# A change to a kernel

A Trainium2 kernel in Tile for eight cores. Each change is traced through the code before it is run; then its result is given, and at the end why.

## The inputs

From the reference program:

~~~python
kernel_name = 'mk_seq_preln_d2_jaxref_r8_d79041'
~~~

The reference program's inputs, by name, type and shape, before any split over the cores:

~~~text
L0_attn_x: bfloat16 [1, 2048, 128]
L0_attn_Wq: bfloat16 [128, 128]
L0_attn_Wk: bfloat16 [128, 128]
L0_attn_Wv: bfloat16 [128, 128]
L0_attn_Wo: bfloat16 [128, 128]
L0_ffn_router_w: bfloat16 [8, 128]
L0_ffn_gate_w: bfloat16 [8, 352, 128]
L0_ffn_up_w: bfloat16 [8, 352, 128]
L0_ffn_down_w: bfloat16 [8, 128, 352]
L1_attn_w_qkv: bfloat16 [128, 3072]
L1_attn_w_conv: bfloat16 [16, 1, 13, 1]
L1_attn_w_fc: bfloat16 [1024, 128]
L1_attn_b_fc: bfloat16 [128]
L1_ffn_gate_w: bfloat16 [8, 128]
L1_ffn_wg: bfloat16 [8, 64, 128]
L1_ffn_wu: bfloat16 [8, 64, 128]
L1_ffn_wd: bfloat16 [8, 128, 64]
L1_ffn_sg: bfloat16 [64, 128]
L1_ffn_su: bfloat16 [64, 128]
L1_ffn_sd: bfloat16 [128, 64]
~~~

## The kernel

This version passes the check below. Parts that the changes do not touch are left out, as marked.

~~~python
import numpy as np
import ml_dtypes
import concourse.bass as bass
from concourse import mybir
BF = mybir.dt.bfloat16
FH = mybir.dt.float16
F32 = mybir.dt.float32
ACT = mybir.ActivationFunctionType
ALU = mybir.AluOpType
AX = mybir.AxisListType
LNEXP = "natural_log_exp_and_others"
GROUPS = [list(range(8))]
CORES = ("core_a", "core_b", "hbm")
NEG = -30000.0
def input_shard_spec():
    return {
        "L0_ffn_gate_w": (CORES, None, None),
        "L0_ffn_up_w": (CORES, None, None),
        "L0_ffn_down_w": (CORES, None, None),
        "L1_attn_w_fc": (CORES, None),
        "L1_ffn_wg": (CORES, None, None),
        "L1_ffn_wu": (CORES, None, None),
        "L1_ffn_wd": (CORES, None, None),
    }
def _slopes():
    return np.power(2.0, -8.0 * np.linspace(0.0, 1.0, 16)).astype(np.float32)
def _tables():
# ... lines 28 to 31 left out
    kc[..., 5] = 1.0
    pos = (128 * np.arange(3)[None, :] + np.arange(128)[:, None] - 192).astype(np.float32)
    al = -pos[:, :, None] * sl[None, None, :]
    hi = al.astype(b).astype(np.float32)
    mid = (al - hi).astype(b).astype(np.float32)
    lo = (al - hi - mid).astype(b).astype(np.float32)
    kc[..., 1], kc[..., 2], kc[..., 3] = hi, mid, lo
    i = np.arange(128)
    a, j = i[:, None] % 32, np.arange(32)[None, :]
    msk = np.concatenate([np.where(j >= a, 0.0, NEG), np.where(j < a, 0.0, NEG)], axis=1)
    k, q = i[:, None], i[None, :]
    tri = np.concatenate([np.where(k >= q, 0.0, NEG), np.where(k < q, 0.0, NEG)], axis=1)
    win = np.concatenate([np.where(k >= q, 2.0, 0.0), np.where(k < q, 2.0, 0.0)], axis=1)
    cb = np.concatenate([kc.reshape(128, 384), msk, tri], axis=1)
    selm = np.zeros((128, 2, 16), np.float32)
    for r in range(6):
# ... lines 48 to 52 left out
    for p in range(8):
        vt[p, 64 * (p % 2) : 64 * (p % 2) + 64, 2] = 1.0
    vt[7, :, 1] = NEG
    rs = np.zeros((8, 16, 2, 128), np.float32)
    for p in range(8):
        for m in range(128):
            r, row = m // 16, m % 16
            if r == p - 1 and 6 <= row < 12:
                rs[p, row, 0, m] = 1.0
            if r == p + 1 and row < 6:
                rs[p, row, 1, m] = 1.0
    ch = np.concatenate([win, selm.reshape(128, 32)], axis=1)
    return cb, ch, vt, rs.reshape(8, 16, 256)
def kernel(tc, ins, outs):
    nc = tc.nc
    out = outs[0]
    V, S, G, T = nc.vector, nc.scalar, nc.gpsimd, nc.tensor
# ... lines 70 to 74 left out
    vpad = nc.dram_tensor("vpad_scratch", [2368], FH)
    ET = mybir.EngineType
    with tc.sbuf_pool(name="sb", bufs=1) as sb, tc.psum_pool(name="ps", bufs=1) as pp, tc.manual_schedule(
        engines={ET.PE, ET.Activation, ET.DVE, ET.Pool}
    ):
        def ps(shape, dt=F32, tag="ps", bufs=6, name="pst"):
            return pp.tile(shape, dt, tag=tag, bufs=bufs, name=name)
        def acc(shape, dt=F32, name="acc"):
            return pp.tile(shape, dt, tag="acc", bufs=2, name=name)
        def st(shape, dt, name):
            return sb.tile(shape, dt, name=name)
        def rt(shape, dt, tag, bufs):
            return sb.tile(shape, dt, name=tag, tag=tag, bufs=bufs)
        def mm(o, l, r, start=True, stop=True):
            T.matmul(o, lhsT=l, rhs=r, start=start, stop=stop, skip_group_check=True)
        pid = nc.sync.partition_id()
        x3 = st([128, 3, 128], BF, "x3")
        xin = ins["L0_attn_x"]
        wl0 = st([128, 4, 128], BF, "wl0")
        for i, n in enumerate(("Wq", "Wk", "Wv")):
            S.dma_start(out=wl0[:, i, :], in_=ins["L0_attn_" + n][:, :])
        cb = st([128, 704], BF, "cb")
        S.dma_start(out=cb[:], in_=cb_d[:, :])
        nc.sync.dma_start(out=x3[:, 0:2, :], in_=xin[0, bass.ds(pid * 256, 256), :].rearrange("(t p) c -> p t c", p=128))
        nc.sync.dma_start(out=x3[:, 2, :], in_=xin[0, bass.ds((pid * 256 + 256) % 2048, 128), :])
        kconst = cb[:, 0:384].rearrange("p (c h e) -> p c h e", c=3, h=16)
        msk64 = cb[:, 384:448].rearrange("p (a b) -> p a b", a=2)
# ... lines 102 to 114 left out
        vt = st([128, 3], F32, "vt")
        nc.sync.dma_start(out=vt[:], in_=vt_d[bass.ds(pid, 1), :, :].rearrange("o p t -> (o p) t"))
        nc.sync.dma_start(out=wl0[:, 3, :], in_=ins["L0_attn_Wo"][:, :])
        qkvw = st([128, 3, 128], BF, "qkvw")
        nc.sync.dma_start(
            out=qkvw[:],
            in_=ins["L1_attn_w_qkv"][:, :].rearrange("c (t n) -> c t n", t=3)[:, :, bass.ds(pid * 128, 128)],
        )
        wfc = st([128, 128], BF, "wfc")
# ... lines 124 to 136 left out
        rselh = st([16, 256], FH, "rselh")
        nc.sync.dma_start(out=rselh[:], in_=rs_d[bass.ds(pid, 1), :, :].rearrange("o p t -> (o p) t"))
        bfc = st([128, 128], BF, "bfc")
        nc.sync.dma_start(out=bfc[:], in_=ins["L1_attn_b_fc"][:].unsqueeze(0).broadcast_to((128, 128)))
        S.preload_act_table_set(LNEXP)
        identf = st([128, 128], F32, "identf")
        G.memset(identf[:], 1.0)
        G.affine_select(out=identf[:], in_=identf[:], pattern=[[1, 128]], compare_op=ALU.is_equal, fill=0.0, base=0, channel_multiplier=-1)
        ident = st([128, 128], BF, "ident")
        V.tensor_copy(ident[:], identf[:])
        zer = st([128, 512], BF, "zer")
        V.memset(zer[:], 0.0)
        cen_t = st([128, 128], BF, "cen")
        V.tensor_scalar(cen_t[:], identf[:], -1.0 / 128, None, op0=ALU.add)
        cen = cen_t[:]
        identh = st([128, 128], FH, "identh")
        V.tensor_copy(identh[:], identf[:])
        mT = st([128, 256], BF, "mT")
        V.memset(mT[:], 0.0)
# ... lines 156 to 160 left out
        qp = qk[:, :, 0:16, :]
        kp = qk[:, :, 16:32, :]
        V.memset(qk[:, 0:2, 0:16, 24:32], 0.0)
        V.memset(qk[:, 0:2, 0:16, 25:29], 1.0)
        vaug = st([128, 3, 16, 17], FH, "vaug")
        V.memset(vaug[:, :, :, 16:17], 1.0)
        ones32 = st([128, 64], F32, "ones32")
        V.memset(ones32[:], 1.0)
        i13 = st([64, 64], F32, "i13")
        V.tensor_scalar(i13[:], identf[0:64, 0:64], 3.25, None, op0=ALU.mult)
        blk4 = st([128, 4], F32, "blk4")
        for hh in range(4):
            G.memset(blk4[32 * hh : 32 * hh + 32, :], 0.0)
            G.memset(blk4[32 * hh : 32 * hh + 32, hh : hh + 1], 1.0)
        abd = st([64, 64], F32, "abd")
        V.memset(abd[:], 0.0)
        xna = st([128, 2, 132], FH, "xna")
        V.memset(xna[:, :, 128:132], 1.0)
        vz = st([1, 128], FH, "vz")
        V.memset(vz[:], 0.0)
# ... lines 181 to 185 left out
        for t in range(13):
            if t == 6:
                G.tensor_scalar(vph[:, t : t + 1], wcv[:, 12 - t : 13 - t], 1.0, None, op0=ALU.add)
            else:
                G.tensor_copy(vph[:, t : t + 1], wcv[:, 12 - t : 13 - t])
        nc.sync.dma_start(out=vpad[0:127].unsqueeze(0), in_=vz[0:1, 0:127])
        nc.sync.dma_start(out=vpad[127:2367].rearrange("(h n) -> h n", h=16), in_=vph[:, 0:140])
        band = st([128, 16, 140], FH, "band")
        vsrc = bass.AP(tensor=vpad[:].tensor, offset=0, ap=[[1, 128], [1, 2240]])
        nc.sync.dma_start(out=band[:].rearrange("p h n -> p (h n)"), in_=vsrc)
        jrev = st([128, 128], FH, "jrev")
        G.memset(jrev[:], 1.0)
        G.affine_select(out=jrev[:], in_=jrev[:], pattern=[[1, 128]], compare_op=ALU.is_equal, fill=0.0, base=-127, channel_multiplier=1)
# ... lines 199 to 201 left out
        G.affine_select(out=sel0[:], in_=sel0[:], pattern=[[1, 8], [0, 128]], compare_op=ALU.is_equal, fill=0.0, base=0, channel_multiplier=-1)
        wa = st([128, 8, 1088], BF, "wa")
        wb_own = st([128, 512], FH, "wb_own")
        wb = st([128, 8, 512], FH, "wb")
        wc_own = st([128, 256], BF, "wc_own")
        wc = st([128, 8, 256], BF, "wc")
        xe_own = st([128, 16], FH, "xe_own")
        xT = st([128, 8, 16], FH, "xT")
        a2a_own = st([64, 8, 130], F32, "a2a_own")
        a2a = st([64, 8, 130], F32, "a2a")
        g_own = st([128, 128], FH, "g_own")
        gall = st([128, 8, 128], FH, "gall")
        y_own = [st([128, 128], BF, f"y_own{c}") for c in range(2)]
        yall = [st([128, 8, 128], BF, f"yall{c}") for c in range(2)]
        with tc.collective(
            replica_groups=GROUPS,
            shared_outs=[wa[:], wb[:], wc[:], xT[:], a2a[:], gall[:], yall[0][:], yall[1][:]],
            sems=8,
        ) as cc:
            def allgather(k, dst, src):
                inc = cc.remote_dma_broadcast_einops(dst[:], src[:], remote_sem=cc.sems[k], repeat="R p f -> S p R f")
                cc.wait_inc(cc.sems[k], inc, acquire=[dst[:]])
            def run(tasks):
                for t in tasks:
                    t()
            def warm(n, t=None):
                w_ = ps([128, 512], name="warm") if t is None else t
                w2 = w_[:] if len(w_.shape) == 2 else w_[:].rearrange("p a b -> p (a b)")
                for _ in range(n):
                    mm(w2, ident[:, 0 : w_.shape[0]], zer[:, 0 : w2.shape[1]])
            qkvT = st([128, 3, 128], BF, "qkvT")
            fown = st([128, 2, 128], FH, "fown")
            shT = st([128, 2, 128], BF, "shT")
            rwT = st([128, 16], F32, "rwT")
            rwb = st([128, 16], BF, "rwb")
            wr0 = st([128, 8], F32, "wr0")
            xTf = st([128, 256], F32, "xTf")
            woT = st([128, 128], F32, "woT")
            th = st([128, 16, 12], FH, "th")
            bt = {}
            def b_gu_t(t, n):
                tp = ps([128, 352], BF, name="tp")
                for j in range(4):
                    T.transpose(tp[:, 88 * j : 88 * j + 88], t[:, j, :], ident[0:88, 0:88])
                bt[n] = tp
            def b_gu_c(n, o):
                S.copy(wa_own[:, o : o + 352], bt[n][:])
            def b_down_t():
                tp = ps([128, 3, 128], BF, name="tp")
                for j in range(3):
                    m = 96 if j == 2 else 128
                    T.transpose(tp[0:m, j, :], down_own[:, 128 * j : 128 * j + m], ident[:])
                bt["d"] = tp
            def b_down_c():
                tp = bt["d"]
                S.copy(wa_own[:, 704:960], tp[:, 0:2, :].rearrange("p a b -> p (a b)"))
                S.copy(wa_own[0:96, 960:1088], tp[0:96, 2, :])
                allgather(0, wa, wa_own)
            def b_qkvT():
                tp = ps([128, 4, 128], BF, name="tp")
                for i in range(3):
                    T.transpose(tp[:, i, :], qkvw[:, i, :], ident[:])
                T.transpose(tp[:, 3, :], wl0[:, 3, :], ident[:])
                S.copy(qkvT[:], tp[:, 0:3, :])
                S.copy(woT[:], tp[:, 3, :])
            def b_m():
                for hp in range(2):
                    m_ps = ps([128, 256], name="m_ps")
                    r = slice(64 * hp, 64 * hp + 64)
                    mm(m_ps[:, 0:128], qkvT[r, 0, :], qkvT[r, 1, :], start=True)
                    mm(m_ps[:, 128:256], qkvT[r, 1, :], qkvT[r, 0, :], start=False)
                    S.activation(wb_own[:, 256 * hp : 256 * hp + 256], m_ps[:], ACT.Copy, scale=0.125)
                allgather(1, wb, wb_own)
            def b_f():
                for hp in range(2):
                    f_ps = ps([128, 128], name="f_ps")
                    r = slice(64 * hp, 64 * hp + 64)
                    mm(f_ps[:], qkvT[r, 2, :], wfc[r, :])
                    S.copy(fown[:, hp, :], f_ps[:])
            def b_wc():
                tp = ps([128, 4, 128], BF, name="tp")
                T.transpose(tp[:, 0, :], f1w[:], ident[:])
                T.transpose(tp[:, 1, :], shw[:], ident[:])
                T.transpose(tp[0:64, 2, :], wds[:, 0, :], ident[:])
                T.transpose(tp[64:128, 2, :], wds[:, 0, :], ident[:])
                T.transpose(tp[0:64, 3, :], wds[:, 1, :], ident[:])
                f1T = st([128, 256], BF, "f1T")
                S.copy(f1T[:], tp[:, 0:2, :].rearrange("p a b -> p (a b)"))
                S.copy(wc_own[:, 128:256], tp[:, 2, :])
                S.copy(shT[0:64, 1, :], tp[0:64, 3, :])
                bt["f1T"] = f1T
            def b_wc2():
                f1T = bt["f1T"]
                c_ps = ps([128, 256], name="cen_ps")
                mm(c_ps[:], cen, f1T[:])
                S.copy(wc_own[:, 0:128], c_ps[:, 0:128])
                S.copy(shT[:, 0, :], c_ps[:, 128:256])
                allgather(2, wc, wc_own)
            def b_rw():
                tp = ps([128, 16], BF, name="tp")
                T.transpose(tp[:], rw[:], ident[0:16, 0:16])
                S.copy(rwb[:], tp[:])
            def b_rw2():
                c_ps = ps([128, 16], name="rw_ps")
                mm(c_ps[:], cen, rwb[:])
                S.copy(rwT[:], c_ps[:])
                o_ps = ps([128, 8], name="wr_ps")
                mm(o_ps[:], wof[:], rwT[:, 0:8])
                S.copy(wr0[:], o_ps[:])
                S.copy(xTf[:], xTb[:, 0:2, :].rearrange("p a b -> p (a b)"))
            def b_th():
                th_ps = ps([128, 16, 12], name="th_ps")
                mm(th_ps[:, :, 0:6], rselh[:, 0:128], band[0:16, :, 128:134])
                mm(th_ps[:, :, 6:12], rselh[:, 128:256], band[0:16, :, 122:128])
                S.copy(th[:], th_ps[:])
            def ln_stats(a, name):
                mv = st([128, 2], F32, name + "_mv")
                bs = st([128, 6], F32, name + "_bs")
                V.bn_stats(bs[:], a)
                V.bn_aggr(mv[:], bs[:])
                ve = st([128, 1], F32, name + "_ve")
                V.tensor_scalar(ve[:], mv[:, 1:2], 1e-5, None, op0=ALU.add)
                rstd = st([128, 1], F32, name + "_rstd")
                G.tensor_tensor(rstd[:], ve[:], mhalf[:], op=ALU.pow)
                return mv, rstd
            warm(6)
            G.tensor_copy(wof[:], wl0[:, 3, :])
            w_ps = ps([128, 384], BF, name="w_ps")
# ... lines 330 to 342 left out
            wcl = st([128, 384], BF, "wcl")
            V.tensor_tensor(wcl[:], wc_ps[:], wch[:], op=ALU.subtract)
            mv0 = st([128, 3, 2], F32, "mv0")
            for c in range(3):
# ... lines 347 to 349 left out
            thr = st([128, 3], F32, "thr")
            V.tensor_scalar(thr[:], mv0[:, :, 1], 1e-5, 1e-12, op0=ALU.add, op1=ALU.mult)
            V.tensor_scalar(qk[:, 2, 16:32, 28], qk[:, 2, 16:32, 24], vt[:, 1:2], None, op0=ALU.mult)
            r_pss = []
            for c in range(3):
# ... lines 355 to 363 left out
            def tr4(src, dst, eng):
                tp = ps([128, 4, 128], BF, name="tp")
                for g in range(4):
                    T.transpose(tp[:, g, :], src[:, 4 * g : 4 * g + 4, :], ident[:])
                (S.copy if eng is S else V.tensor_copy)(dst, tp[:])
# ... lines 369 to 404 left out
            mts = {}
            def max_mm(c, g2, hp):
                tiles = mts[c, g2, hp] = []
                for hh in (2 * hp, 2 * hp + 1):
# ... lines 409 to 412 left out
                for gi in range(2):
                    g = 2 * g2 + gi
                    for I in range(4):
                        for hh, s_ps in tiles:
# ... lines 417 to 421 left out
                            )
            def max_red(c, g2, hp):
                for hh, s_ps in mts[c, g2, hp]:
                    h0 = 8 * g2 + hh
                    V.tensor_reduce(nm[:, c, h0 : h0 + 5 : 4], s_ps[:], axis=AX.X, op=ALU.max, negate=True)
            def max_fin(c):
                V.tensor_copy(qp[:, c, :, 24], nm[:, c, :])
                V.tensor_tensor(qp[:, c, :, 29], nm[:, c, :], qp[:, c, :, 24], op=ALU.subtract)
            o_pss = [acc([128, 16, 17], name=f"o_ps{c}") for c in range(2)]
            pend = []
            def st_pair(c, g2, hp, engs=None):
                tiles = []
                late = g2 == 1 or hp == 1
# ... lines 435 to 462 left out
            def pv(n):
                for _ in range(n):
                    c, g2, hh, pT = pend.pop(0)
                    for gi in range(2):
                        h = 4 * (2 * g2 + gi) + hh
                        for seg in range(2):
                            mm(o_pss[c][:, h, :], pT[:, gi, seg, :], vaug[:, c + seg, h, :], start=c not in seen, stop=True)
                            seen.add(c)
# ... lines 471 to 576 left out
            def gmm(i):
                c, units, m = work[i]
                g_ps = ps([128, 4, 128], name="g_ps")
                for k, (e, j) in enumerate(units):
                    mm(g_ps[0:m, k, :], wa[:, e, 128 * j : 128 * j + m], xb[:, c, :], start=(k == 0))
                sg = rt([128, 4, 128], BF, "sg", 4)
                S.activation(sg[0:m], g_ps[0:m], ACT.Silu)
                gs[i] = sg
            def umm(i):
                c, units, m = work[i]
                u_ps = ps([128, 4, 128], name="u_ps")
                for k, (e, j) in enumerate(units):
                    mm(u_ps[0:m, k, :], wa[:, e, 352 + 128 * j : 352 + 128 * j + m], xm[:, c, e, :], start=(k == 0))
                hb = rt([128, 4, 128], BF, "hb", 5)
                V.tensor_tensor(hb[0:m], u_ps[0:m], gs[i][0:m], op=ALU.mult)
                hbs[i] = hb
            def down(i):
                c, units, m = work[i]
                if i % 6 == 0:
                    y_pss.append(acc([128, 128], name="y_ps"))
                for k, (e, j) in enumerate(units):
                    mm(
                        y_pss[c][:], hbs[i][0:m, k, :], wa[0:m, e, 704 + 128 * j : 832 + 128 * j],
                        start=(i % 6 == 0 and k == 0), stop=(i % 6 == 5 and k == 3),
                    )
            def xmask(c, e4):
                b_ps = ps([128, 4, 128], name="b_ps")
                for k in range(4):
                    mm(b_ps[:, k, :], sel0[:, 4 * e4 + k, :], mT[:, 128 * c : 128 * c + 128], start=(k == 0))
                S.copy(xmm[:, c, 4 * e4 : 4 * e4 + 4, :], b_ps[:])
            def xmul(c, e4):
                v_ = slice(4 * e4, 4 * e4 + 4)
                V.tensor_tensor(xm[:, c, v_, :], xmm[:, c, v_, :], xb[:, c, :].unsqueeze(1).broadcast_to((128, 4, 128)), op=ALU.mult)
# ... lines 610 to 642 left out
            def post2a(c):
                V.tensor_tensor(x2[:, c, :], y_pss[c][:], x1[:, c, :], op=ALU.add)
                sts.append(ln_stats(x2[:, c, :], f"l1{c}"))
            def post2b(c):
                mv, rstd = sts[c]
                V.tensor_scalar(xna[:, c, 0:128], x2[:, c, :], mv[:, 0:1], rstd[:], op0=ALU.subtract, op1=ALU.mult)
# ... lines 649 to 664 left out
            e_ps = ps([128, 16], name="e_ps")
            wt = acc([128, 512], name="wt")
            warm(6, wt)
            mm(e_ps[:], xna[:, 0, 0:128], selm[:, 0:16], start=True, stop=False)
            mm(e_ps[:], xna[:, 1, 0:128], selm[:, 16:32], start=False, stop=True)
            V.tensor_copy(xe_own[:], e_ps[:])
            allgather(3, xT, xe_own)
            G.tensor_tensor(x2b[:], x2[:], bfc[:].unsqueeze(1).broadcast_to((128, 2, 128)), op=ALU.add)
            xt_ps = ps([128, 2, 128], FH, name="xt_ps")
            xr_ps = ps([128, 2, 128], name="xr_ps")
            for c in range(2):
                T.transpose(xt_ps[:, c, :], xna[:, c, 0:128], identh[:])
                mm(xr_ps[:, c, :], xna[:, c, 0:128], jrev[:])
            S.copy(xnT[:], xt_ps[:].rearrange("p a b -> p (a b)"))
            S.copy(xrT[:], xr_ps[:])
            warm(4, wt)
            xl = xT[:, :, 12:16]
            ko_ps = ps([128, 2, 32], name="ko_ps")
            for hp in range(2):
                mm(ko_ps[:, hp, :], wb_own[:, 256 * hp + 128 : 256 * hp + 256], xl)
            xlc = st([128, 32], FH, "xlc")
            V.tensor_copy(xlc[:].rearrange("p (a b) -> p a b", a=8), xl)
            ko = st([128, 2, 32], FH, "ko")
            S.copy(ko[:], ko_ps[:])
            k_pss = [ps([128, 8, 32], name=f"k_ps{i}") for i in range(2)]
            q_ps = ps([128, 16, 32], name="q_ps")
            for h in range(16):
                b = 256 * (h % 2)
                mm(k_pss[h // 8][:, h % 8, :], wb[:, h // 2, b + 128 : b + 256], xl)
            KT = st([128, 16, 32], FH, "KT")
# ... lines 695 to 699 left out
            QT = st([128, 512], FH, "QT")
            S.copy(QT[:], q_ps[:].rearrange("p a b -> p (a b)"))
            KTf = KT[:].rearrange("p a b -> p (a b)")
            s2o = ps([64, 32], name="s2o")
            for hp in range(2):
                mm(s2o[32 * hp : 32 * hp + 32, :], xlc[:], ko[:, hp, :])
            s2 = ps([128, 4, 32], name="s2")
            for hh in range(4):
                mm(s2[32 * hh : 32 * hh + 32, :, :], xlc[:], KT[:].rearrange("p (g a) k -> p g a k", a=4)[:, :, hh, :])
            a1 = st([128, 3, 16, 32], FH, "a1")
            acT = st([128, 4, 256], FH, "acT")
            s1s, t1s, d1s = {}, {}, {}
            def s1_mm(c):
                s1 = ps([128, 16, 32], name="s1")
                lhs = xrT[:, c, :] if c < 2 else xT[:].rearrange("p a b -> p (a b)")
                mm(s1[:].rearrange("p a b -> p (a b)"), lhs, KTf)
                s1s[c] = s1
            def s1_max(c):
                m1 = st([128, 16], F32, f"m1_{c}")
                V.tensor_reduce(m1[:], s1s[c][:], axis=AX.X, op=ALU.max)
                d1s[c] = m1
            def s1_sub(c):
                t1 = st([128, 16, 32], F32, f"t1_{c}")
                V.tensor_tensor(t1[:], s1s[c][:], d1s[c][:].unsqueeze(2).broadcast_to((128, 16, 32)), op=ALU.subtract)
                t1s[c] = t1
            def s1_exp(c):
                S.activation(t1s[c][:], t1s[c][:], ACT.Exp)
            def s1_sum(c):
                d1_ = st([128, 16], F32, f"d1c_{c}")
                V.tensor_reduce(d1_[:], t1s[c][:], axis=AX.X, op=ALU.add)
                V.reciprocal(d1_[:], d1_[:])
                G.tensor_tensor(a1[:, c], t1s[c][:], d1_[:].unsqueeze(2).broadcast_to((128, 16, 32)), op=ALU.mult)
            nm3 = st([128, 4], F32, "nm3")
            p3 = st([128, 4, 256], FH, "p3")
            p3T = st([128, 2, 512], FH, "p3T")
            s3s = []
            def s3_mm():
                for g2 in range(2):
                    s3 = ps([128, 2, 256], name="s3")
                    for k in range(2):
                        g = 2 * g2 + k
                        mm(s3[:, k, :], QT[:, 128 * g : 128 * g + 128], xnT[:])
                    s3s.append(s3)
            def s3_max(g2):
                V.tensor_reduce(nm3[:, 2 * g2 : 2 * g2 + 2], s3s[g2][:], axis=AX.X, op=ALU.max, negate=True)
                for k in range(2):
                    g = 2 * g2 + k
                    S.activation(p3[:, g, :], s3s[g2][:, k, :], ACT.Exp, bias=nm3[:, g : g + 1])
            def s3_tr(c):
                tp = ps([128, 4, 128], FH, name="tp")
                for g in range(4):
                    T.transpose(tp[:, g, :], p3[:, g, 128 * c : 128 * c + 128], identh[:])
                S.copy(p3T[:, c, :], tp[:].rearrange("p a b -> p (a b)"))
            def s3_u(lo, hi):
                u3 = ps([64, 3, 130], name="u3")
                for s_ in range(lo, hi):
                    for c in range(2):
                        mm(u3[:, s_ - lo, 0:129], p3T[:, c, 64 * s_ : 64 * s_ + 64], xna[:, c, 0:129], start=(c == 0), stop=(c == 1))
                S.copy(a2a_own[:, lo:hi, 0:129], u3[:, 0 : hi - lo, 0:129])
            def s3_send():
                mm_ps = ps([64, 4, 2], name="mm_ps")
                mm(mm_ps[:, :, 0], identf[:, 0:64], nm3[:])
                mm(mm_ps[:, :, 1], identf[:, 64:128], nm3[:])
                V.tensor_copy(a2a_own[:, :, 129], mm_ps[:].rearrange("p a b -> p (a b)"))
                inc = cc.remote_dma_broadcast_einops(a2a[:], a2a_own[:], remote_sem=cc.sems[4], rearrange="R p S f -> S p R f")
                cc.wait_inc(cc.sems[4], inc, acquire=[a2a[:]])
            s3_mm()
            s1_mm(0)
            m2 = st([128, 4], F32, "m2")
            V.tensor_reduce(m2[:], s2[:], axis=AX.X, op=ALU.max)
            e2t = st([128, 4, 32], F32, "e2t")
            V.tensor_tensor(e2t[:], s2[:], m2[:].unsqueeze(2).broadcast_to((128, 4, 32)), op=ALU.subtract)
            S.activation(e2t[:], e2t[:], ACT.Exp)
            nmo = st([64, 1], F32, "nmo")
            V.tensor_reduce(nmo[:], s2o[:], axis=AX.X, op=ALU.max, negate=True)
            eo = st([64, 32], F32, "eo")
            so = st([64, 1], F32, "so")
            S.activation(eo[:], s2o[:], ACT.Exp, bias=nmo[:], accum_out=so[:])
            s3_max(0)
            sm2 = st([128, 4], F32, "sm2")
            V.tensor_reduce(sm2[:], e2t[:], axis=AX.X, op=ALU.add)
            V.reciprocal(sm2[:], sm2[:])
            V.tensor_tensor(e2t[:], e2t[:], sm2[:].unsqueeze(2).broadcast_to((128, 4, 32)), op=ALU.mult)
            warm(3, wt)
            cs_ps = ps([128, 4], name="cs_ps")
            mm(cs_ps[:], e2t[:].rearrange("p a b -> p (a b)"), blk4[:])
            ro = st([64, 1], F32, "ro")
            V.reciprocal(ro[:], so[:])
            for hp in range(2):
                r = slice(32 * hp, 32 * hp + 32)
                V.tensor_scalar(abd[r, r], eo[r, :], ro[r, 0:1], None, op0=ALU.mult)
            at_ps = ps([64, 64], name="at_ps")
            T.transpose(at_ps[:], abd[:], identf[0:64, 0:64])
            cm = st([128, 1], F32, "cm")
            V.tensor_reduce(cm[:], cs_ps[:], axis=AX.X, op=ALU.max)
            dg = st([128, 128], F32, "dg")
            V.tensor_scalar(dg[:], identf[:], cm[:], None, op0=ALU.mult)
            cb_ps = ps([64, 128], name="cb_ps")
            warm(3, wt)
            mm(cb_ps[:], ones32[:], dg[:])
            atb = st([64, 64], F32, "atb")
            S.copy(atb[:], at_ps[:])
            s3_max(1)
            y0_ps = ps([64, 64], name="y0_ps")
            mm(y0_ps[:], atb[:], atb[:])
            cmax = st([64, 1], F32, "cmax")
            V.tensor_reduce(cmax[:], cb_ps[:], axis=AX.X, op=ALU.max)
            cinv = st([64, 1], F32, "cinv")
            V.reciprocal(cinv[:], cmax[:])
            fin = {}
            def pinv():
                cols = 128
                X = st([64, 128], F32, "X0")
                V.tensor_scalar(X[:, 0:64], y0_ps[:], cinv[:, 0:1], -4.0, op0=ALU.mult, op1=ALU.mult)
                V.tensor_scalar(X[:, 64:128], abd[:], cinv[:, 0:1], None, op0=ALU.mult)
                for it in range(6):
                    lo = 64 if it == 5 else 0
                    q_ps = ps([64, 128], name="q_ps")
                    warm(1 if it else 3, wt)
                    mm(q_ps[:], X[:, 0:64], X[:])
                    W2 = st([64, 64], F32, f"W2_{it}")
                    V.tensor_scalar(W2[:], q_ps[:, 0:64], 1.0 / 256, None, op0=ALU.mult)
                    B = st([64, 128], F32, f"B_{it}")
                    V.scalar_tensor_tensor(B[:, lo:], in0=X[:, lo:], scalar=28.0, in1=q_ps[:, lo:], op0=ALU.mult, op1=ALU.add)
                    t_ps = ps([64, 128], name="t_ps")
                    warm(1, wt)
                    mm(t_ps[:, lo:], W2[:], B[:, lo:])
                    D = st([64, 128], F32, f"D_{it}")
                    V.scalar_tensor_tensor(D[:, lo:], in0=X[:, lo:], scalar=52.0 / 15, in1=q_ps[:, lo:], op0=ALU.mult, op1=ALU.add)
                    yield
                    Xn = st([64, 128], F32, f"X_{it + 1}")
                    V.scalar_tensor_tensor(Xn[:, lo:], in0=D[:, lo:], scalar=15.0 / 16, in1=t_ps[:, lo:], op0=ALU.mult, op1=ALU.add)
                    X = Xn
                    yield
                fin["Zt"] = X[:, 64:128]
            c_pss = []
            def conv_main(g2):
                c_ps = ps([128, 2, 256], name="c_ps")
                c_pss.append(c_ps)
                for gi in range(2):
                    for hh in range(4):
                        h = 4 * (2 * g2 + gi) + hh
                        o_ = c_ps[32 * hh : 32 * hh + 32, gi, :]
                        mm(o_[:, 0:134], a1[:, 0, h, :], band[:, h, 6:140], start=(gi == 0), stop=False)
                        mm(o_[:, 122:256], a1[:, 1, h, :], band[:, h, 0:134], start=False, stop=False)
            def conv_halo(g2):
                for gi in range(2):
                    for hh in range(4):
                        h = 4 * (2 * g2 + gi) + hh
                        o_ = c_pss[g2][32 * hh : 32 * hh + 32, gi, :]
                        mm(o_[:, 0:6], a1[:, 2, h, :], th[:, h, 0:6], start=False, stop=False)
                        mm(o_[:, 250:256], a1[:, 2, h, :], th[:, h, 6:12], start=False, stop=(gi == 1))
                S.copy(acT[:, 2 * g2 : 2 * g2 + 2, :], c_pss[g2][:])
            un = st([64, 128], F32, "un")
            wr = st([64, 8], F32, "wr")
            def comb_w():
                mx = st([64, 1], F32, "mx")
                V.tensor_reduce(mx[:], a2a[:, :, 129], axis=AX.X, op=ALU.min)
                S.activation(wr[:], a2a[:, :, 129], ACT.Exp, bias=mx[:], scale=-1.0)
            dw = st([64, 8, 64], F32, "dw")
            def comb_d():
                V.tensor_tensor(dw[:], identf[0:64, 0:64].unsqueeze(1).broadcast_to((64, 8, 64)), wr[:].unsqueeze(2).broadcast_to((64, 8, 64)), op=ALU.mult)
            def comb():
                uc = ps([64, 129], name="uc")
                for r_ in range(8):
                    mm(uc[:], dw[:, r_, :], a2a[:, r_, 0:129], start=(r_ == 0), stop=(r_ == 7))
                rl = st([64, 1], F32, "rl")
                V.reciprocal(rl[:], uc[:, 128:129])
                V.tensor_scalar(un[:], uc[:, 0:128], rl[:, 0:1], None, op0=ALU.mult)
            L = lambda f, *a: (lambda: f(*a))
            bg = [
                [L(s3_tr, 0), L(s3_tr, 1)],
                [L(s1_max, 0)],
                [L(s3_u, 0, 3), L(s1_mm, 1)],
                [L(s1_sub, 0), L(s3_u, 3, 6)],
                [L(s3_u, 6, 8), s3_send, L(s1_exp, 0)],
                [L(s1_max, 1)],
                [L(s1_mm, 2)],
                [L(s1_sub, 1), L(s1_exp, 1)],
                [L(s1_sum, 0)],
                [L(s1_max, 2)],
                [L(s1_sum, 1), comb_w, comb_d, comb],
            ]
            for k_, _ in enumerate(pinv()):
                if k_ < len(bg):
                    run(bg[k_])
            Zt = fin["Zt"]
            zu_ps = ps([128, 64], name="zu_ps")
            mm(zu_ps[:], un[:], Zt)
            zu = st([128, 64], FH, "zu")
            V.tensor_copy(zu[:], zu_ps[:])
            g_ps = ps([128, 128], name="g_ps2")
            for k in range(4):
                hp = k % 2
                mm(g_ps[32 * k : 32 * k + 32, :], zu[:, 32 * hp : 32 * hp + 32], fown[:, hp, :])
            V.tensor_scalar(g_own[:], g_ps[:], vt[:, 2:3], None, op0=ALU.mult)
            allgather(5, gall, g_own)
            s1_sub(2)
            s1_exp(2)
            S.preload_act_table(ACT.Silu)
            s1_sum(2)
            conv_main(0)
            conv_main(1)
            conv_halo(0)
            conv_halo(1)
            xx3 = st([128, 2, 128], F32, "xx3")
            xf3 = st([128, 2, 128], F32, "xf3")
            xb3 = st([128, 2, 128], BF, "xb3")
            xxT = acc([128, 256], name="xxT")
            for c in range(2):
                mm(xxT[:, 128 * c : 128 * c + 128], x2b[:, c, :], identf[:], start=(c == 0), stop=False)
            sts = []
            yas = []
            for c in range(2):
                ya_ps = ps([128, 128], name="ya_ps")
                for r_ in range(8):
                    mm(ya_ps[:], acT[:, r_ // 2, 128 * c : 128 * c + 128], gall[:, r_, :], start=(r_ == 0), stop=(r_ == 7))
                yas.append(ya_ps)
            for r_ in range(8):
                mm(xxT[:], gall[:, r_, :], acT[:, r_ // 2, :], start=False, stop=(r_ == 7))
            for c in range(2):
                V.tensor_tensor(xx3[:, c, :], yas[c][:], x2b[:, c, :], op=ALU.add)
                sts.append(ln_stats(xx3[:, c, :], f"ln4{c}"))
            V.tensor_copy(xb3[:], xxT[:].rearrange("p (a b) -> p a b", a=2))
            V.tensor_copy(xf3[:], xxT[:].rearrange("p (a b) -> p a b", a=2))
            l3_ps = ps([128, 2, 8], name="l3_ps")
            for c in range(2):
# ... lines 927 to 929 left out
            for c in range(2):
                g_ = ps([128, 8, 64], name="g_")
                mm(g_[:], xb3[:, c, :], wc[:, :, 0:64])
                gps.append(g_)
            for c in range(2):
                u_ = ps([128, 8, 64], name="u_")
                mm(u_[:], xb3[:, c, :], wc[:, :, 64:128])
                ups.append(u_)
                mm(sh_ps[:, c, :], xb3[:, c, :], shT[:, 0, :], start=(c == 0))
            lm3 = st([128, 2], F32, "lm3")
            V.tensor_reduce(lm3[:], l3_ps[:], axis=AX.X, op=ALU.max)
            dl = st([128, 2, 8], F32, "dl")
            V.tensor_tensor(dl[:], l3_ps[:], lm3[:].unsqueeze(2).broadcast_to((128, 2, 8)), op=ALU.subtract)
            hr = st([128, 2], F32, "hr")
            th3 = st([128, 2, 8], F32, "th3")
# ... lines 945 to 996 left out
~~~

## The check

Each version is built for the chip and then run in the instruction-level simulator with its race detector on. The run must end, and the outputs must be finite and agree with the reference within bounds. A version can fail by a data race, a semaphore race, a deadlock, NaN or inf, wrong values, a read of memory that it has not written, or a refusal by the build. The simulator fills memory that was never written with NaN and refuses most reads of bytes that still belong to an earlier tile. Tile gives a tile its slot at its first write; tiles of one tag take their slots in the order in which the code first writes them, while other ready work may be reordered; a deadlock over slots is found when the kernel is built.

## Change 1, to the kernel above

~~~diff
--- before.py
+++ after.py
@@ -56,10 +56,10 @@
     rs = np.zeros((8, 16, 2, 128), np.float32)
     for p in range(8):
         for m in range(128):
-            r, row = m // 16, m % 16
-            if r == p - 1 and 6 <= row < 12:
+            side, row = (m % 32) // 16, m % 16
+            if side == 0 and p > 0 and 6 <= row < 12:
                 rs[p, row, 0, m] = 1.0
-            if r == p + 1 and row < 6:
+            if side == 1 and p < 7 and row < 6:
                 rs[p, row, 1, m] = 1.0
     ch = np.concatenate([win, selm.reshape(128, 32)], axis=1)
     return cb, ch, vt, rs.reshape(8, 16, 256)
@@ -88,6 +88,7 @@
         def mm(o, l, r, start=True, stop=True):
             T.matmul(o, lhsT=l, rhs=r, start=start, stop=stop, skip_group_check=True)
         pid = nc.sync.partition_id()
+        pidg = G.partition_id()
         x3 = st([128, 3, 128], BF, "x3")
         xin = ins["L0_attn_x"]
         wl0 = st([128, 4, 128], BF, "wl0")
@@ -164,14 +165,8 @@
         V.memset(qk[:, 0:2, 0:16, 25:29], 1.0)
         vaug = st([128, 3, 16, 17], FH, "vaug")
         V.memset(vaug[:, :, :, 16:17], 1.0)
-        ones32 = st([128, 64], F32, "ones32")
-        V.memset(ones32[:], 1.0)
-        i13 = st([64, 64], F32, "i13")
-        V.tensor_scalar(i13[:], identf[0:64, 0:64], 3.25, None, op0=ALU.mult)
-        blk4 = st([128, 4], F32, "blk4")
-        for hh in range(4):
-            G.memset(blk4[32 * hh : 32 * hh + 32, :], 0.0)
-            G.memset(blk4[32 * hh : 32 * hh + 32, hh : hh + 1], 1.0)
+        onesh = st([128, 64], FH, "onesh")
+        V.memset(onesh[:], 1.0)
         abd = st([64, 64], F32, "abd")
         V.memset(abd[:], 0.0)
         xna = st([128, 2, 132], FH, "xna")
@@ -207,8 +202,9 @@
         wc = st([128, 8, 256], BF, "wc")
         xe_own = st([128, 16], FH, "xe_own")
         xT = st([128, 8, 16], FH, "xT")
-        a2a_own = st([64, 8, 130], F32, "a2a_own")
-        a2a = st([64, 8, 130], F32, "a2a")
+        a2a_own = st([64, 8, 66], F32, "a2a_own")
+        a2a = st([64, 8, 66], F32, "a2a")
+        a2a_oh, a2a_h = a2a_own[:].bitcast(FH), a2a[:].bitcast(FH)
         g_own = st([128, 128], FH, "g_own")
         gall = st([128, 8, 128], FH, "gall")
         y_own = [st([128, 128], BF, f"y_own{c}") for c in range(2)]
@@ -684,6 +680,9 @@
                 mm(ko_ps[:, hp, :], wb_own[:, 256 * hp + 128 : 256 * hp + 256], xl)
             xlc = st([128, 32], FH, "xlc")
             V.tensor_copy(xlc[:].rearrange("p (a b) -> p a b", a=8), xl)
+            xh = st([128, 2, 16], FH, "xh")
+            G.tensor_copy(xh[:, 0:1, :], xT[:, bass.ds((pidg + 7) % 8, 1), :])
+            G.tensor_copy(xh[:, 1:2, :], xT[:, bass.ds((pidg + 1) % 8, 1), :])
             ko = st([128, 2, 32], FH, "ko")
             S.copy(ko[:], ko_ps[:])
             k_pss = [ps([128, 8, 32], name=f"k_ps{i}") for i in range(2)]
@@ -706,13 +705,12 @@
             s2 = ps([128, 4, 32], name="s2")
             for hh in range(4):
                 mm(s2[32 * hh : 32 * hh + 32, :, :], xlc[:], KT[:].rearrange("p (g a) k -> p g a k", a=4)[:, :, hh, :])
-            a1 = st([128, 3, 16, 32], FH, "a1")
+            a1 = st([128, 2, 16, 32], FH, "a1")
             acT = st([128, 4, 256], FH, "acT")
             s1s, t1s, d1s = {}, {}, {}
             def s1_mm(c):
                 s1 = ps([128, 16, 32], name="s1")
-                lhs = xrT[:, c, :] if c < 2 else xT[:].rearrange("p a b -> p (a b)")
-                mm(s1[:].rearrange("p a b -> p (a b)"), lhs, KTf)
+                mm(s1[:].rearrange("p a b -> p (a b)"), xrT[:, c, :], KTf)
                 s1s[c] = s1
             def s1_max(c):
                 m1 = st([128, 16], F32, f"m1_{c}")
@@ -729,6 +727,23 @@
                 V.tensor_reduce(d1_[:], t1s[c][:], axis=AX.X, op=ALU.add)
                 V.reciprocal(d1_[:], d1_[:])
                 G.tensor_tensor(a1[:, c], t1s[c][:], d1_[:].unsqueeze(2).broadcast_to((128, 16, 32)), op=ALU.mult)
+            th1 = st([128, 4, 32], F32, "th1")
+            a1h = st([128, 4, 32], FH, "a1h")
+            def sh_mm():
+                s1 = ps([128, 4, 32], name="s1h")
+                for g in range(4):
+                    mm(s1[32 * g : 32 * g + 32].rearrange("p a b -> p (a b)"), xh[:].rearrange("p a b -> p (a b)"), KTf[:, 128 * g : 128 * g + 128])
+                s1s[2] = s1
+            def sh_max():
+                m1 = st([128, 4], F32, "m1_2")
+                V.tensor_reduce(m1[:], s1s[2][:], axis=AX.X, op=ALU.max)
+                V.tensor_tensor(th1[:], s1s[2][:], m1[:].unsqueeze(2).broadcast_to((128, 4, 32)), op=ALU.subtract)
+                S.activation(th1[:], th1[:], ACT.Exp)
+            def sh_sum():
+                d1_ = st([128, 4], F32, "d1c_2")
+                V.tensor_reduce(d1_[:], th1[:], axis=AX.X, op=ALU.add)
+                V.reciprocal(d1_[:], d1_[:])
+                G.tensor_tensor(a1h[:], th1[:], d1_[:].unsqueeze(2).broadcast_to((128, 4, 32)), op=ALU.mult)
             nm3 = st([128, 4], F32, "nm3")
             p3 = st([128, 4, 256], FH, "p3")
             p3T = st([128, 2, 512], FH, "p3T")
@@ -754,13 +769,14 @@
                 u3 = ps([64, 3, 130], name="u3")
                 for s_ in range(lo, hi):
                     for c in range(2):
-                        mm(u3[:, s_ - lo, 0:129], p3T[:, c, 64 * s_ : 64 * s_ + 64], xna[:, c, 0:129], start=(c == 0), stop=(c == 1))
-                S.copy(a2a_own[:, lo:hi, 0:129], u3[:, 0 : hi - lo, 0:129])
-            def s3_send():
+                        mm(u3[:, s_ - lo, :], p3T[:, c, 64 * s_ : 64 * s_ + 64], xna[:, c, 0:130], start=(c == 0), stop=(c == 1))
+                S.copy(a2a_oh[:, lo:hi, 0:130], u3[:, 0 : hi - lo, :])
+            def s3_mx():
                 mm_ps = ps([64, 4, 2], name="mm_ps")
                 mm(mm_ps[:, :, 0], identf[:, 0:64], nm3[:])
                 mm(mm_ps[:, :, 1], identf[:, 64:128], nm3[:])
-                V.tensor_copy(a2a_own[:, :, 129], mm_ps[:].rearrange("p a b -> p (a b)"))
+                S.copy(a2a_own[:, :, 65], mm_ps[:].rearrange("p a b -> p (a b)"))
+            def s3_send():
                 inc = cc.remote_dma_broadcast_einops(a2a[:], a2a_own[:], remote_sem=cc.sems[4], rearrange="R p S f -> S p R f")
                 cc.wait_inc(cc.sems[4], inc, acquire=[a2a[:]])
             s3_mm()
@@ -768,6 +784,7 @@
             m2 = st([128, 4], F32, "m2")
             V.tensor_reduce(m2[:], s2[:], axis=AX.X, op=ALU.max)
             e2t = st([128, 4, 32], F32, "e2t")
+            e2h = st([128, 4, 32], FH, "e2h")
             V.tensor_tensor(e2t[:], s2[:], m2[:].unsqueeze(2).broadcast_to((128, 4, 32)), op=ALU.subtract)
             S.activation(e2t[:], e2t[:], ACT.Exp)
             nmo = st([64, 1], F32, "nmo")
@@ -775,54 +792,45 @@
             eo = st([64, 32], F32, "eo")
             so = st([64, 1], F32, "so")
             S.activation(eo[:], s2o[:], ACT.Exp, bias=nmo[:], accum_out=so[:])
-            s3_max(0)
             sm2 = st([128, 4], F32, "sm2")
             V.tensor_reduce(sm2[:], e2t[:], axis=AX.X, op=ALU.add)
             V.reciprocal(sm2[:], sm2[:])
-            V.tensor_tensor(e2t[:], e2t[:], sm2[:].unsqueeze(2).broadcast_to((128, 4, 32)), op=ALU.mult)
-            warm(3, wt)
-            cs_ps = ps([128, 4], name="cs_ps")
-            mm(cs_ps[:], e2t[:].rearrange("p a b -> p (a b)"), blk4[:])
+            V.tensor_tensor(e2h[:], e2t[:], sm2[:].unsqueeze(2).broadcast_to((128, 4, 32)), op=ALU.mult)
             ro = st([64, 1], F32, "ro")
             V.reciprocal(ro[:], so[:])
+            cs_ps = ps([64, 4, 128], name="cs_ps")
+            for hh in range(4):
+                mm(cs_ps[:, hh, :], onesh[32 * hh : 32 * hh + 32, :], e2h[32 * hh : 32 * hh + 32].rearrange("p a b -> p (a b)"), start=True)
             for hp in range(2):
                 r = slice(32 * hp, 32 * hp + 32)
                 V.tensor_scalar(abd[r, r], eo[r, :], ro[r, 0:1], None, op0=ALU.mult)
             at_ps = ps([64, 64], name="at_ps")
             T.transpose(at_ps[:], abd[:], identf[0:64, 0:64])
-            cm = st([128, 1], F32, "cm")
-            V.tensor_reduce(cm[:], cs_ps[:], axis=AX.X, op=ALU.max)
-            dg = st([128, 128], F32, "dg")
-            V.tensor_scalar(dg[:], identf[:], cm[:], None, op0=ALU.mult)
-            cb_ps = ps([64, 128], name="cb_ps")
-            warm(3, wt)
-            mm(cb_ps[:], ones32[:], dg[:])
+            cmax = st([64, 1], F32, "cmax")
+            V.tensor_reduce(cmax[:], cs_ps[:], axis=AX.XY, op=ALU.max)
+            cinv = st([64, 1], F32, "cinv")
+            V.reciprocal(cinv[:], cmax[:])
             atb = st([64, 64], F32, "atb")
-            S.copy(atb[:], at_ps[:])
-            s3_max(1)
+            V.tensor_copy(atb[:], at_ps[:])
             y0_ps = ps([64, 64], name="y0_ps")
             mm(y0_ps[:], atb[:], atb[:])
-            cmax = st([64, 1], F32, "cmax")
-            V.tensor_reduce(cmax[:], cb_ps[:], axis=AX.X, op=ALU.max)
-            cinv = st([64, 1], F32, "cinv")
-            V.reciprocal(cinv[:], cmax[:])
+            s3_max(0)
+            s3_max(1)
             fin = {}
             def pinv():
-                cols = 128
                 X = st([64, 128], F32, "X0")
+                V.tensor_scalar(X[:, 64:128], abd[:], cinv[:, 0:1], None, op0=ALU.mult)
                 V.tensor_scalar(X[:, 0:64], y0_ps[:], cinv[:, 0:1], -4.0, op0=ALU.mult, op1=ALU.mult)
-                V.tensor_scalar(X[:, 64:128], abd[:], cinv[:, 0:1], None, op0=ALU.mult)
                 for it in range(6):
                     lo = 64 if it == 5 else 0
                     q_ps = ps([64, 128], name="q_ps")
-                    warm(1 if it else 3, wt)
                     mm(q_ps[:], X[:, 0:64], X[:])
+                    yield
                     W2 = st([64, 64], F32, f"W2_{it}")
                     V.tensor_scalar(W2[:], q_ps[:, 0:64], 1.0 / 256, None, op0=ALU.mult)
                     B = st([64, 128], F32, f"B_{it}")
                     V.scalar_tensor_tensor(B[:, lo:], in0=X[:, lo:], scalar=28.0, in1=q_ps[:, lo:], op0=ALU.mult, op1=ALU.add)
                     t_ps = ps([64, 128], name="t_ps")
-                    warm(1, wt)
                     mm(t_ps[:, lo:], W2[:], B[:, lo:])
                     D = st([64, 128], F32, f"D_{it}")
                     V.scalar_tensor_tensor(D[:, lo:], in0=X[:, lo:], scalar=52.0 / 15, in1=q_ps[:, lo:], op0=ALU.mult, op1=ALU.add)
@@ -847,45 +855,45 @@
                     for hh in range(4):
                         h = 4 * (2 * g2 + gi) + hh
                         o_ = c_pss[g2][32 * hh : 32 * hh + 32, gi, :]
-                        mm(o_[:, 0:6], a1[:, 2, h, :], th[:, h, 0:6], start=False, stop=False)
-                        mm(o_[:, 250:256], a1[:, 2, h, :], th[:, h, 6:12], start=False, stop=(gi == 1))
+                        r = slice(32 * (2 * g2 + gi), 32 * (2 * g2 + gi) + 32)
+                        T.matmul(o_[:, 0:6], lhsT=a1h[r, hh, :], rhs=th[r, h, 0:6], start=False, stop=False, skip_group_check=True, tile_position=(r.start, 32 * hh))
+                        T.matmul(o_[:, 250:256], lhsT=a1h[r, hh, :], rhs=th[r, h, 6:12], start=False, stop=(gi == 1), skip_group_check=True, tile_position=(r.start, 32 * hh))
                 S.copy(acT[:, 2 * g2 : 2 * g2 + 2, :], c_pss[g2][:])
             un = st([64, 128], F32, "un")
             wr = st([64, 8], F32, "wr")
+            dw = st([64, 8, 64], FH, "dw")
+            ucs = []
             def comb_w():
                 mx = st([64, 1], F32, "mx")
-                V.tensor_reduce(mx[:], a2a[:, :, 129], axis=AX.X, op=ALU.min)
-                S.activation(wr[:], a2a[:, :, 129], ACT.Exp, bias=mx[:], scale=-1.0)
-            dw = st([64, 8, 64], F32, "dw")
-            def comb_d():
-                V.tensor_tensor(dw[:], identf[0:64, 0:64].unsqueeze(1).broadcast_to((64, 8, 64)), wr[:].unsqueeze(2).broadcast_to((64, 8, 64)), op=ALU.mult)
-            def comb():
-                uc = ps([64, 129], name="uc")
-                for r_ in range(8):
-                    mm(uc[:], dw[:, r_, :], a2a[:, r_, 0:129], start=(r_ == 0), stop=(r_ == 7))
+                V.tensor_reduce(mx[:], a2a[:, :, 65], axis=AX.X, op=ALU.min)
+                S.activation(wr[:], a2a[:, :, 65], ACT.Exp, bias=mx[:], scale=-1.0)
+                G.tensor_tensor(dw[:], identf[0:64, 0:64].unsqueeze(1).broadcast_to((64, 8, 64)), wr[:].unsqueeze(2).broadcast_to((64, 8, 64)), op=ALU.mult)
+            def comb(lo, hi):
+                if lo == 0:
+                    ucs.append(ps([64, 129], name="uc"))
+                for r_ in range(lo, hi):
+                    mm(ucs[0][:], dw[:, r_, :], a2a_h[:, r_, 0:129], start=(r_ == 0), stop=(r_ == 7))
+            def comb_u():
                 rl = st([64, 1], F32, "rl")
-                V.reciprocal(rl[:], uc[:, 128:129])
-                V.tensor_scalar(un[:], uc[:, 0:128], rl[:, 0:1], None, op0=ALU.mult)
+                V.reciprocal(rl[:], ucs[0][:, 128:129])
+                V.tensor_scalar(un[:], ucs[0][:, 0:128], rl[:, 0:1], None, op0=ALU.mult)
             L = lambda f, *a: (lambda: f(*a))
             bg = [
-                [L(s3_tr, 0), L(s3_tr, 1)],
-                [L(s1_max, 0)],
-                [L(s3_u, 0, 3), L(s1_mm, 1)],
-                [L(s1_sub, 0), L(s3_u, 3, 6)],
-                [L(s3_u, 6, 8), s3_send, L(s1_exp, 0)],
-                [L(s1_max, 1)],
-                [L(s1_mm, 2)],
-                [L(s1_sub, 1), L(s1_exp, 1)],
-                [L(s1_sum, 0)],
-                [L(s1_max, 2)],
-                [L(s1_sum, 1), comb_w, comb_d, comb],
+                [L(s3_tr, 1)], [L(s3_u, 0, 3), s3_mx], [L(s1_max, 0)],
+                [L(s3_u, 3, 6)], [L(s3_u, 6, 8), s3_send], [L(s1_sub, 0), L(s1_exp, 0)],
+                [L(s1_mm, 1)], [sh_mm], [L(s1_max, 1)],
+                [], [], [L(s1_sub, 1), L(s1_exp, 1)],
+                [], [comb_w], [sh_max],
+                [L(comb, 0, 4)], [L(comb, 4, 8)], [],
             ]
+            s3_tr(0)
             for k_, _ in enumerate(pinv()):
-                if k_ < len(bg):
-                    run(bg[k_])
+                run(bg[k_])
+            comb_u()
             Zt = fin["Zt"]
             zu_ps = ps([128, 64], name="zu_ps")
             mm(zu_ps[:], un[:], Zt)
+            s1_sum(0)
             zu = st([128, 64], FH, "zu")
             V.tensor_copy(zu[:], zu_ps[:])
             g_ps = ps([128, 128], name="g_ps2")
@@ -894,10 +902,12 @@
                 mm(g_ps[32 * k : 32 * k + 32, :], zu[:, 32 * hp : 32 * hp + 32], fown[:, hp, :])
             V.tensor_scalar(g_own[:], g_ps[:], vt[:, 2:3], None, op0=ALU.mult)
             allgather(5, gall, g_own)
-            s1_sub(2)
-            s1_exp(2)
             S.preload_act_table(ACT.Silu)
-            s1_sum(2)
+            s1_sum(1)
+            sh_sum()
+            xxT = acc([128, 256], name="xxT")
+            for c in range(2):
+                mm(xxT[:, 128 * c : 128 * c + 128], x2b[:, c, :], identf[:], start=(c == 0), stop=False)
             conv_main(0)
             conv_main(1)
             conv_halo(0)
@@ -905,9 +915,6 @@
             xx3 = st([128, 2, 128], F32, "xx3")
             xf3 = st([128, 2, 128], F32, "xf3")
             xb3 = st([128, 2, 128], BF, "xb3")
-            xxT = acc([128, 256], name="xxT")
-            for c in range(2):
-                mm(xxT[:, 128 * c : 128 * c + 128], x2b[:, c, :], identf[:], start=(c == 0), stop=False)
             sts = []
             yas = []
             for c in range(2):
~~~

### Trace

1. The hunks, in order:
 - `rs` gets a row map by `side`, period 32.
 - `pidg` is a partition id on Pool.
 - `ones32`, `i13` and `blk4` go; `onesh` [128,64] FH comes.
 - `a2a_own` and `a2a` shrink to [64,8,66] F32, with FH views.
 - `xh` [128,2,16] is copied from `xT` by Pool.
 - `a1` loses slot 2; `s1_mm` loses its halo case.
 - `sh_mm`, `sh_max` and `sh_sum` build `a1h` [128,4,32], using a "ps" tile.
 - `s3_u` writes 130 columns; `s3_mx` is split off.
 - `e2h` and a new `cs_ps` [64,4,128] replace `cs_ps`, `dg` and `cb_ps`.
 - `pinv` gains a yield per trip and loses its warms.
 - `conv_halo` uses K=32 matmuls with `tile_position`.
 - `comb` is split in two, `dw` becomes FH, and `bg` has 18 entries.
 - `xxT` and the `s1_sum` calls move.

2. Halo map. Does `th` still meet the right `a1h` row? For m = 32g+16*side+row, `rs` selects row `row` of `band`. The left half needs side 0, row 6..11 and p>0; the right half needs side 1, row 0..5 and p<7. `xh[:, 0:1, :]` is core p-1 and `xh[:, 1:2, :]` is core p+1, so column 16*side+row of `xh` is the same index. `sh_mm` puts group g at partitions 32g..32g+31 with heads 4g..4g+3 in the free dimension. In `conv_halo`, h = 4*(2*g2+gi)+hh and `r` starts at 32*(2*g2+gi). For g2=0, gi=1, hh=2: h=6, r=32..63, and `a1h[r, 2, :]` holds head 6. At p=0, `(0+7)%8`=7 is in range and `th` is zero there. The indices agree.

3. `xh` producers and engine. `allgather(3, xT, xe_own)` waits with `acquire=[dst[:]]` before the Pool copies in program order. Both operands are SBUF, so Pool may touch them. `xh` is written in both halves before `sh_mm` reads it.

4. Packed exchange. A row is 66 F32 = 132 FH. `a2a_oh[:, lo:hi, 0:130]` covers F32 words 0..64, and word 65 is written by `s3_mx`. The ranges 0:3, 3:6 and 6:8 cover eight slots. `xna[:, c, 0:130]` includes ones from the memset of 128:132, so column 129 is defined. `u3` is 3*130*4 = 1560 bytes, within one bank. Each `s_` pair closes before the next `start` clears the bank's bits. `s3_mx` runs at entry 1 and `s3_send` at entry 4, after the last `s3_u`. Every sent byte is written.

5. Yields. Each trip yields three times: after the `q_ps` matmul, after `D` and after `Xn`. Six trips make 18, and `bg` has 6 rows of 3 = 18, so `bg[k_]` stays in range. `comb(0,4)` is entry 15 and `comb(4,8)` entry 16, after `comb_w` at 13. `sh_max` at 14 follows `sh_mm` at 7.

6. Slots of tag "ps", six. At `cs_ps` the live ones are two `s3`, `s1` and `cs_ps`, with `s2` and `s2o` already past their readers in program order. `at_ps` makes five, and `y0_ps` comes after both are read. At entry 7 `s1`(1), `s1h`, `q_ps` and `t_ps` give at most four. From entry 15 `uc` joins `q_ps` and `t_ps`. No wait is left on a later reader. `xxT` is placed in "acc" after the last printed warm on `wt`.

7. New `cs_ps`. The lines are `mm(cs_ps[:, hh, :], onesh[32 * hh : 32 * hh + 32, :], e2h[32 * hh : 32 * hh + 32]...)`. The operands start at partitions 0, 32, 64 and 96 with K=32, so the four matmuls sit in row groups 0 to 3. The output is partitions 0..63, columns 128*hh..128*hh+127 of one tile. Size: 4*128*4 = 2048 bytes, one bank exactly. All four write the same two quadrants of the same bank. Does TensorE program order keep them apart? The Trainium skill, on the tensor engine, states that matmuls start and end in program order, but that small matmuls in distinct row groups run concurrently, with starts about 4 ns apart. On PSUM it states that different row tiles may not access one bank at the same time, that software must synchronize them, and that two such writes into one bank and quadrant raise the collision at four or more fp32 columns per matmul. Here each writes 128 columns. Between hh=0 and hh=1 nothing stands: no other engine's read, no wait, no separate tile. Tile gives two TensorE instructions queue order only. `start=True` governs the written bits and separates no accesses. Disjoint columns do not help, since the collision goes by bank and quadrant. The suspicion stands.

8. The printed `b_m` and `b_f`, by contrast, split K at partition 0 and 64 but allocate `m_ps` or `f_ps` inside the `hp` loop, so each row tile has its own bank. `s2` uses different output quadrants with K=128, which are column tiles. `max_mm` is partly left out.

9. `conv_halo`. `c_pss[g2]` is 2*256*4 = 2048 bytes, one bank. For g2=0, gi=0 runs at row 0 for hh 0..3 and gi=1 at row 32 for hh 0..3. At the boundary, (gi=0, hh=3) writes quadrant 3 at row tile 0. The next ones, (gi=1, hh=0..3), write quadrants 0..3 of the same bank from row tile 1. Each writes 6 columns. `tile_position=(r.start, 32 * hh)` states the tile and orders nothing. It is a second instance of the same hazard, with accumulation, and g2=1 repeats it at rows 64 and 96.

10. Remaining operands. `dw` and `a2a_h` are both FH. `onesh` and `e2h` are both FH. `th1` and `a1h` are SBUF on Pool. `AX.XY` over [64,4,128] gives the maximum over all 512 column sums, with the same value in each partition, which matches the former `cmax`. `i13` has no printed reader left; unseen lines are not judged.

11. Weighing. Indexing, packing, slots and yields close. Met first is `cs_ps`: four adjacent matmuls of four row tiles write one bank and quadrant with nothing ordering their access. It is present on every schedule, since their relative order is fixed and no wait lies between them. `conv_halo` follows with the same fault. The forecast is a PSUM bank conflict reported as a race, at `cs_ps` first.

Verdict before the run: it fails with a data race (chance of passing: 20 in 100).

### Result

The version failed with a data race.

~~~text
concourse.bass_interp.WorkerRaceCondition: Worker process crashed during simulation: 1 (exit code 1), 2 (exit code 1), 3 (exit code 1), 4 (exit code 1), 6 (exit code 1), 7 (exit code 1), 8 (exit code 1)
Worker 1 raised bass_rust.PsumBankConflict: PSUM bank conflict (core 0): PE WRITE(cs_ps_1363) and the earlier PE WRITE(cs_ps_1363) both use PSUM bank 5, partitions 0-31, and nothing orders them: the earlier instruction is PE instruction #1263 and engine PE is only synchronized with PE instructions through #1251. PSUM collision: two Tensor Engine matmuls from different row tiles (stationary operands at SBUF partitions 0 and 32, tiling mode 32x64) write the same PSUM bank quadrant (partitions 0-63 and 0-63) without ordering. The PE array runs different row tiles of one tiling mode concurrently;  [cut]
Prior Instruction I-1364 :  PE Matmult wait:S[DVE_88]>=134 out=[dt.float32@cs_ps_1363_set:[[512, 64], [1, 128]]] in=[dt.float16@e2h_1349_set:[[128, 32], [1, 128]], dt.float16@onesh_175_set:[[64, 32], [1, 64]]] start_tensor_calc=True stop_tensor_calc=True tile_size=(32, 64) tile_position=(0, 0) ldweights=False  layer=timed_kernel
Current Instruction I-1365 :  PE Matmult out=[dt.float32@cs_ps_1363_set+128:[[512, 64], [1, 128]]] in=[dt.float16@e2h_1349_set+4096:[[128, 32], [1, 128]], dt.float16@onesh_175_set+2048:[[64, 32], [1, 64]]] start_tensor_calc=True stop_tensor_calc=True tile_size=(32, 64) tile_position=(32, 0) ldweights=False  layer=timed_kernel
Prior Instruction Traceback:
File "kernel.py", line 803, in kernel
mm(cs_ps[:, hh, :], onesh[32 * hh : 32 * hh + 32, :], e2h[32 * hh : 32 * hh + 32].rearrange("p a b -> p (a b)"), start=True)
File "kernel.py", line 89, in mm
T.matmul(o, lhsT=l, rhs=r, start=start, stop=stop, skip_group_check=True)
~~~

## Trying a fix

Step 7 found it: I-1364 and I-1365 are `cs_ps` for hh=0 and hh=1, stationary partitions 0 and 32, bank 5. The earlier is PE #1263; PE is synchronized through #1251. The message is cut. Step 9's `conv_halo` needs the same cure: full-K matmuls over zeroed blocks.

~~~diff
--- before.py
+++ after.py
@@ -166,6 +166,8 @@
         vaug = st([128, 3, 16, 17], FH, "vaug")
         V.memset(vaug[:, :, :, 16:17], 1.0)
-        onesh = st([128, 64], FH, "onesh")
-        V.memset(onesh[:], 1.0)
+        onesh = st([128, 4, 64], FH, "onesh")
+        V.memset(onesh[:], 0.0)
+        for hh in range(4):
+            V.memset(onesh[32 * hh : 32 * hh + 32, hh, :], 1.0)
         abd = st([64, 64], F32, "abd")
         V.memset(abd[:], 0.0)
@@ -235,4 +237,5 @@
             woT = st([128, 128], F32, "woT")
             th = st([128, 16, 12], FH, "th")
+            V.memset(th[:], 0.0)
             bt = {}
             def b_gu_t(t, n):
@@ -310,5 +313,6 @@
                 mm(th_ps[:, :, 0:6], rselh[:, 0:128], band[0:16, :, 128:134])
                 mm(th_ps[:, :, 6:12], rselh[:, 128:256], band[0:16, :, 122:128])
-                S.copy(th[:], th_ps[:])
+                for g in range(4):
+                    S.copy(th[32 * g : 32 * g + 32, 4 * g : 4 * g + 4, :], th_ps[32 * g : 32 * g + 32, 4 * g : 4 * g + 4, :])
             def ln_stats(a, name):
                 mv = st([128, 2], F32, name + "_mv")
@@ -801,5 +805,5 @@
             cs_ps = ps([64, 4, 128], name="cs_ps")
             for hh in range(4):
-                mm(cs_ps[:, hh, :], onesh[32 * hh : 32 * hh + 32, :], e2h[32 * hh : 32 * hh + 32].rearrange("p a b -> p (a b)"), start=True)
+                mm(cs_ps[:, hh, :], onesh[:, hh, :], e2h[:].rearrange("p a b -> p (a b)"), start=True)
             for hp in range(2):
                 r = slice(32 * hp, 32 * hp + 32)
@@ -856,7 +860,6 @@
                         h = 4 * (2 * g2 + gi) + hh
                         o_ = c_pss[g2][32 * hh : 32 * hh + 32, gi, :]
-                        r = slice(32 * (2 * g2 + gi), 32 * (2 * g2 + gi) + 32)
-                        T.matmul(o_[:, 0:6], lhsT=a1h[r, hh, :], rhs=th[r, h, 0:6], start=False, stop=False, skip_group_check=True, tile_position=(r.start, 32 * hh))
-                        T.matmul(o_[:, 250:256], lhsT=a1h[r, hh, :], rhs=th[r, h, 6:12], start=False, stop=(gi == 1), skip_group_check=True, tile_position=(r.start, 32 * hh))
+                        mm(o_[:, 0:6], a1h[:, hh, :], th[:, h, 0:6], start=False, stop=False)
+                        mm(o_[:, 250:256], a1h[:, hh, :], th[:, h, 6:12], start=False, stop=(gi == 1))
                 S.copy(acT[:, 2 * g2 : 2 * g2 + 2, :], c_pss[g2][:])
             un = st([64, 128], F32, "un")
~~~

Every matmul into `cs_ps` and `c_pss` now contracts all 128 partitions, so no two row tiles share a bank. Zeros in `onesh` and `th` leave only the wanted 32 rows in each sum. `onesh` grows from 128 to 512 bytes per partition, while the change frees more in `a1` and `a2a`; no PSUM tile is added. The remaining risk is a hidden fault in the fp16 exchange, the dynamic `xh` reads or an unseen reader of `th`. Chance of passing: 85 in 100.

The patched version passed the check.

The run confirms that full-K operands clear the conflict at `cs_ps` and that the check finds nothing else; the patched version was not run on a chip. The patch cures the fault: all matmuls into the bank of `cs_ps`, and into each bank of `c_pss`, now use one row tile, the full array height. It gives up the K=32 tiles and their `tile_position`, and splits the copy into `th` in four. The `conv_halo` hunk was not tested alone, so that second fault is not proven.

## Why change 1 failed

The deciding rule is in the message and in the Trainium skill on PSUM: matmuls of different row tiles of one tiling mode may not write one bank and quadrant unordered, and queue order does not separate them. Before the change, `cs_ps` came from one matmul and the halo from full-K operands, so a single row tile wrote each bank.

The fault is not only the simulator's: on trn2 the skill gives error 1004 as measured for such writes from 4 fp32 columns up, and these write 128.

The trace in hindsight. The forecast was right, and step 7 decided it.

Step 3 says "`allgather(3, xT, xe_own)` waits". Its `cc.wait_inc` only declares the count and holds no engine; the Pool copies wait because they read `xT`, named in `acquire=`. The finding there stands.

Step 9's second fault in `conv_halo` was never reported, since the failing run stopped earlier. Its lines support it as likely, and the patched version removes it with full-K operands.

The halo map and packing closed in steps 2 and 4 were not reached in full by the failing run. The patched version keeps both and passes with right values. The index range of step 5 and the absence of a slot deadlock in step 6 were already tested when the failing version was built, since `bg[k_]` is indexed there and such a deadlock is found there.

To carry over. When matmuls use K=32 or K=64 operands that start at different partitions, whether slices of one product or separate products, check whether two row tiles write the same PSUM bank and quadrant with nothing but queue order between them. Disjoint columns or an explicit `tile_position` order nothing between row tiles. A PSUM tile of its own for each row tile, or full-K operands with zeroed rows as here, keeps them apart.
